# A change to a kernel

A Trainium2 kernel in raw Bass. Each change is traced through the code before it is run; then its result is given, and at the end why.

## The inputs

The reference program's inputs, by name, type and shape:

~~~text
x: float32 [8, 256, 1024]
ctx_4096: float32 [8, 256, 1024]
L0_attn_q_weight: float32 [1024, 1024]
L0_attn_q_scale: float32 [1024]
L0_attn_k_weight: float32 [256, 1024]
L0_attn_k_scale: float32 [256]
L0_attn_v_weight: float32 [256, 1024]
L0_attn_v_scale: float32 [256]
L0_attn_o_weight: float32 [1024, 1024]
L0_attn_o_scale: float32 [1024]
L0_xattn_Wq_d: float32 [1024, 128]
L0_xattn_W_qk: float32 [128, 1024]
L0_xattn_Wkv_d: float32 [1024, 64]
L0_xattn_Wv_u: float32 [64, 1024]
L0_ffn_U1: float32 [1024, 256]
L0_ffn_V1: float32 [256, 5504]
L0_ffn_U2: float32 [2752, 256]
L0_ffn_V2: float32 [256, 1024]
L0_ffn_b1: float32 [5504]
L0_ffn_b2: float32 [1024]
~~~

## The kernel

This version passes the check below. Parts that the changes do not touch are left out, as marked.

~~~python
from contextlib import ExitStack
import concourse.bass as bass
from concourse import mybir
F32 = mybir.dt.float32
F32R = mybir.dt.float32r
F16 = mybir.dt.float16
ALU = mybir.AluOpType
ACT = mybir.ActivationFunctionType
AX = mybir.AxisListType
BATCH, SEQ, D = 8, 256, 1024
P = 128
TOK = BATCH * SEQ
KB = D // P
GT = 512
NG = TOK // GT
TILES = GT // P
GB = GT // SEQ
QT = SEQ // P
HEADS, KV_HEADS = 32, 8
HD = D // HEADS
REP = HEADS // KV_HEADS
KVD = KV_HEADS * HD
KT = KVD // P
UH = GB * REP
HP = REP // 2
SUB = 3 * HD
XH, XD = 16, 64
XPAIRS = XH // 2
LQ = 128
XUH = GB * 2
INTER, RANK = 2752, 256
RB = RANK // P
FB = (INTER + P - 1) // P
FLAST = INTER - (FB - 1) * P
CB = 4
CHUNKS = (FB + CB - 1) // CB
LN_EPS = 1e-5
SIGN_EPS = 1e-8
PASSES = ((0, 0), (0, 1), (1, 0))
AHEAD = 3
LEAD = 2 * UH
Q_STACKS = 4
GROUP_HEADS = KV_HEADS * UH
SELF_UNITS = NG * KV_HEADS
SELF_HEADS = SELF_UNITS * UH
ON_SCALAR = (1, 3, 5, 7)
PT_RING, FOLD_RING = 8, 4
QB, VB, OB = KB, KB + KT, KB + 2 * KT
NSC = OB + KB
def attention_order(first, heads, side, lead):
    order = []
    for n in range(AHEAD):
        order.append(("score", first + n))
    order.append(("exp", first))
    for piece in lead:
        order += piece
    rest, finish = [], []
    for n in range(heads + 1):
        if n + AHEAD < heads:
            order.append(("score", first + n + AHEAD))
        if n < heads:
            order.append(("flip", first + n))
            if n + 1 < heads:
                order.append(("exp", first + n + 1))
            order.append(("evac", first + n))
        order += rest
        rest = []
        for piece in side.get(n, []):
            order.append(piece[0])
            rest += piece[1:]
        if finish:
            order += finish.pop(0)
        if n >= 1:
            m = n - 1
            if m % 2 == 1:
                order.append(("values", (first + m) // 2))
            if m % XUH == XUH - 1:
                unit = (first + m) // XUH
                order.append(("xend", unit))
                finish += [[("xcopy", unit)], [("xfin", unit), ("xfin_out", unit)]]
    late = rest
    for f in finish:
        late = late + f
    return order, late
def self_order():
    order = [("scales",), ("scales_out",)]
# ... lines 87 to 101 left out
    for k in range(len(items) + 1):
# ... lines 103 to 106 left out
        for _ in range(load_at.get(k, 0)):
            order.append(loads.pop(0))
    order += [("ones",)] + signs(3) + loads + [("wload", 5)]
    q_parts = lambda g, tq: [[("q", g, tq, c)] + ([("q_out", g, tq)] if c == KB - 1 else []) for c in range(KB)]
    key = lambda g, kt: [("k", g, kt), ("k_out", g, kt)]
    value = lambda g, i: [("v", g, i), ("v_out", g, i)]
    o_parts = lambda g, i: [[("o", g, i, 0)], [("o", g, i, 1), ("o_out", g, i)]]
    top = lambda U: [("top", U), ("top_out", U)]
    score = lambda g, i: ("pre", g * GROUP_HEADS + i)
    order += key(0, 0)
    for part in q_parts(0, 0):
        order += part
    order += [("row_v", 0), ("row_v_out", 0)] + value(0, 0) + value(0, 1)
    for c, part in enumerate(q_parts(0, 1)):
        order += part + [score(0, c)]
    order += flip_sign(3) + key(0, 1) + top(0) + signs(4) + [("wload", OB)]
    for c, part in enumerate(q_parts(0, 2)):
        order += part + [score(0, UH + c)]
    for part in q_parts(0, 3):
        order += part
    order += flip_sign(4)
    for g in range(NG):
        side = {}
        def put(i, *piece, side=side):
            side.setdefault(i, []).extend(piece)
        if g:
            for i in range(2 * TILES - 4, 2 * TILES):
                for part in o_parts(g - 1, i):
                    put(2 * (i - 4), *part)
        for tq in range(4, KB):
            for c, part in enumerate(q_parts(g, tq)):
                put((tq - 4) * UH + 2 + c, *part)
        if g == 0:
            for tq, at in ((5, 1), (6, 9), (7, 17)):
                put(at, *signs(tq))
                put(at + 4, *flip_sign(tq))
                if tq < 7:
                    put(at + 1, ("wload", tq + 1))
            for i, at in enumerate((3, 13, 21, 41, 44, 48, 52, 56)):
                put(at, ("abs", OB + i))
                put(at + 1, ("sign", OB + i))
# ... lines 148 to 150 left out
        if g + 1 < NG:
            for m, at in enumerate((7, 15, 23, 31) if g else (15, 20, 24, 31)):
                put(at, ("load", "x", g + 1, m))
                put(at + 5, ("norm", "x", g + 1, m))
# ... lines 155 to 157 left out
            chunks = [part for tq in range(3) for part in q_parts(g + 1, tq)]
            for c, part in enumerate(chunks):
                put(43 + c * 21 // len(chunks), *part)
        put(55, ("o_load", g, 0))
        if g + 1 < NG:
            put(57, ("o_load", g, 1))
        else:
            put(7, ("raw_load", 1))
            for m, at in enumerate((12, 16, 20, 36)):
                put(at, ("load", "c", 0, m))
            put(34, ("raw_split", 1))
            for m, at in enumerate((34, 36, 38, 42)):
                for h in range(2):
                    put(at + h, *turn("c", 0, m, h))
            for m, at in enumerate((38, 40, 44, 45)):
                put(at, ("load", "y", 0, m))
                put(at + 6, ("norm", "y", 0, m))
            for c in range(KB):
                put(46 + c, ("lowkv", 0, c))
            put(46 + KB - 1, ("lowkv_out", 0))
            for m in range(TILES):
                for h in range(2):
                    put(56 + 2 * m + h, *turn("y", 0, m, h))
            for i, at in ((0, 58), (2, 60), (3, 62)):
                put(at, ("raw_load", i))
        late = []
        ends = {}
        for i in range(GROUP_HEADS + 12):
            step = []
            if i < GROUP_HEADS:
                step.append(("tile", g * GROUP_HEADS + i))
            if i + LEAD < GROUP_HEADS:
                step.append(score(g, i + LEAD))
            if i % UH == 1 and i // UH + 1 < KV_HEADS:
                step += top(g * KV_HEADS + i // UH + 1)
            step += side.get(i, [])
            s = (g * GROUP_HEADS + i - 5) // 4
            if i >= 5 and (i - 5) % 4 == 0 and i - 5 < GROUP_HEADS + 4:
                if i >= 9:
                    step.append(("sums", s - 1))
                    if (s - 1) % GB:
                        for k, piece in enumerate(("sum_turn", "recip_turn", "finish")):
                            ends[i + 1 + k] = (piece, (s - 1) // GB)
                if i - 5 < GROUP_HEADS:
                    step += [("mix", s)] + ([("mix_out", s // GB)] if s % GB else [])
            if i in ends:
                step.append(ends[i])
            if i < GROUP_HEADS:
                order += step
            elif step:
                late.append(step)
        if g == 0:
            order += [("row_o", 0), ("row_o_out", 0), ("row_o", 1), ("row_o_out", 1)]
        if g + 1 < NG:
            n = g + 1
            order += key(n, 0) + late[0] + late[1] + key(n, 1) + late[2] + late[3]
            order += value(n, 0) + late[4] + value(n, 1) + late[5]
            stream = [part for i in range(4) for part in o_parts(g, i)]
            for c in range(UH):
                order += [score(n, 2 * c), score(n, 2 * c + 1)] + stream[c]
                if c == 3:
                    order += top(n * KV_HEADS) + [("o_load", g, 2)]
            order.append(("o_load", g, 3))
            for part in q_parts(n, 3):
                order += part
        else:
            order += late[0] + late[1] + [("raw_split", 0), ("o_load", g, 1)] + o_parts(g, 0)[0]
            order += late[2] + late[3] + late[4] + [("lowq", 0), ("lowq_out", 0), ("raw_split", 2)] + late[5]
            order += o_parts(g, 0)[1]
            for i in range(1, 2 * TILES):
                for part in o_parts(g, i):
                    order += part
                if i in (1, 3):
                    order.append(("o_load", g, i // 2 + 2))
                if i == 2:
                    order.append(("raw_split", 3))
                if i in (3, 4):
                    order += [("xq", 0, i - 3), ("xq_out", 0, i - 3)]
    return order
def cross_order():
    tile = lambda g, t: ("y", g, t) if t < TILES else ("c", g, t - TILES)
    load = lambda g, t: ("load", *tile(g, t))
    turn = lambda g, t, h: [("turn", *tile(g, t), h), ("split", *tile(g, t), h)]
    whole = lambda *piece: [piece, (piece[0] + "_out", *piece[1:])]
    low_kv = lambda g: [("lowkv", g, c) for c in range(KB)] + [("lowkv_out", g)]
    order = [("xg_load", 0, j) for j in range(XPAIRS)]
    late = []
    for g in range(NG):
        if g:
            order += whole("lowq", g) + late + whole("xq", g, 0) + whole("xq", g, 1) + low_kv(g)
        else:
            order += [load(1, t) for t in range(3)]
        for i in range(5):
            order += whole("vup", g, i)
        side = {}
# ... lines 253 to 268 left out
        if g + 1 == NG:
            for j in range(TILES):
                side.setdefault((3 + j) * XUH, []).append([("load", "z", 0, j)])
            for j in range(TILES):
                side.setdefault((4 + j) * XUH, []).append([("norm", "z", 0, j)])
        body, late = attention_order(g * XPAIRS * XUH, XPAIRS * XUH, side, lead)
        order += body
    return order + late
def ffn_order():
    turn = lambda g, i: [("turn", "z", g, i // 2, i % 2), ("split", "z", g, i // 2, i % 2)]
    order = [("u1_load", 0), ("u2_zero",)]
# ... lines 280 to 294 left out
    for g in range(NG):
# ... lines 296 to 301 left out
        if g + 1 < NG:
            for i, f in enumerate((5, 6, 7, 11)):
                plan[f].append([("load", "z", g + 1, i)])
                plan[f + 1].append([("norm", "z", g + 1, i)])
# ... lines 306 to 334 left out
ORDER = self_order() + [("phase", 2)] + cross_order() + [("phase", 3)] + ffn_order()
BANKED = {"scales": "scales_out", "sturn": "sevac", "turn": "split", "row_v": "row_v_out", "row_o": "row_o_out",
# ... lines 337 to 339 left out
CHUNKED = ("q", "o", "down", "lowkv")
def bank_uses():
    free, count, out = [(0, None), (1, None)], [0, 0], {}
    back = {v: k for k, v in BANKED.items()}
    for step in ORDER:
        if step[0] in BANKED and not (step[0] in CHUNKED and step[-1]):
            b, giver = free.pop(0)
            key = step[1:-1] if step[0] in CHUNKED else step[1:]
            out[(BANKED[step[0]], *key)] = (b, count[b], giver)
            count[b] += 1
        elif step[0] in back:
            free.append((out[step][0], step))
    return out
def ordinals(*kinds):
    return {step: i for i, step in enumerate(s for s in ORDER if s[0] in kinds)}
def row_buffers():
    out, before, last, count = {}, {}, {}, {"xin": 0, "xres": 0}
    for step in ORDER:
# ... lines 358 to 362 left out
        elif step[0] in ("o_load", "v2_load") or step in (("u1_load", 0), ("raw_load", 1)):
# ... lines 364 to 372 left out
        before[step] = last.get((ring, b))
        last[ring, b] = step
    return out, before
BANK_USE = bank_uses()
ROWS, ROWS_BEFORE = row_buffers()
SPLIT = ordinals("split")
NORM = ordinals("norm")
SIGN = ordinals("sign")
EVAC_SIGN = ordinals("sevac")
STACK = ordinals("k_out", "q_out")
XSTACK = ordinals("xq_out")
STORES = {}
# ... lines 385 to 390 left out
    def __init__(self, eng):
        self.eng, self.met = eng, {}
    def wait_ge(self, sem, value):
        if self.met.get(id(sem), 0) < value:
            self.eng.wait_ge(sem, value)
            self.met[id(sem)] = value
def as_f32(a):
    return a.bitcast(F32) if a.dtype == F32R else a
def build_program(nc, x, ctx_in, wq, qs, wk, ks, wv, vs, wo, os_, wq_d, w_qk, wkv_d, wv_u,
                  u1, v1, u2, v2, b1, b2, out):
    ctx = ExitStack()
    def sb(name, shape, dt, where=ctx):
        return where.enter_context(nc.sbuf_tensor(name, shape, dt))
    def semaphore(name):
        return ctx.enter_context(nc.semaphore(name))
    x1 = nc.dram_tensor("x1_scratch", [TOK, D], F32, kind="Internal").ap()
    x2 = nc.dram_tensor("x2_scratch", [TOK, D], F32, kind="Internal").ap()
# ... lines 408 to 416 left out
    ones = sb("ones", [P, P], F32, attn_mem)
# ... lines 418 to 435 left out
    OT = [sb("attnT_hi", [P, KB, GT], F16, mem), sb("attnT_lo", [P, KB, GT], F16, mem)]
# ... lines 437 to 448 left out
    PT = wide[0:PT_RING]
# ... lines 450 to 485 left out
    bank = [ctx.enter_context(nc.psum_tensor(f"bank{i}", [P, GT], F32)) for i in range(8)]
    tops, tiles, mixed, summed = bank[0:2], bank[2:4], bank[4], bank[5]
# ... lines 488 to 497 left out
    sem = {n: semaphore(n) for n in names}
    proj_full = [semaphore(f"proj{i}_full") for i in range(2)]
    evacuated = [semaphore(f"turned{i}_evacuated") for i in range(2)]
    landed = {"xin": [semaphore(f"xin{i}_landed") for i in range(3)],
              "xres": [semaphore(f"x_res{i}_landed") for i in range(2)]}
    stored = [semaphore(f"x_res{i}_stored") for i in range(2)]
    top_stacked = [semaphore(f"top_rows{i}_stacked") for i in range(2)]
    stacked = [semaphore(f"hi_lo{i}_stacked") for i in range(2)]
    xstacked = [semaphore(f"xhi_lo{i}_stacked") for i in range(2)]
    xg_landed = [semaphore(f"x_group{j}_landed") for j in range(XPAIRS)]
    x2_stored = [semaphore(f"x2_stored{j}") for j in range(XPAIRS)]
    iw_landed = [semaphore(f"inner_weights{c}_landed") for c in range(CHUNKS)]
    last_stored = [semaphore(f"last_out_stored{m}") for m in range(TILES)]
    def bank_of(*out_step):
        b, use, _ = BANK_USE[out_step]
        return proj[b], proj_full[b], use
# ... lines 514 to 520 left out
        if kind in ("row_v_out", "row_o_out"):
            return sem["row_copied"], 1 if kind == "row_v_out" else at[0] + 2
        if kind in ("k_out", "q_out"):
# ... lines 524 to 545 left out
    def bank_free(e, *out_step):
        giver = BANK_USE[out_step][2]
        if giver:
            e.wait_ge(*copied_out(*giver))
    def row_of(*load_step):
        ring, b, use = ROWS[load_step]
        return row_tile[ring][b], landed[ring][b], 16 * (use + 1)
# ... lines 553 to 565 left out
    def self_rows_used(e):
        _, full, use = bank_of("q_out", NG - 1, KV_HEADS - 1)
        e.wait_ge(full, use + 1)
    def query_stacks_used(e):
        uses = NG * (KT + KB) // 2
        for b in range(2):
            e.wait_ge(stacked[b], 48 * uses)
        e.wait_ge(sem["tiled"], SELF_HEADS - UH)
    def x1_ready(e, g):
        for m in range(TILES):
            e.wait_ge(*released(("o_load", g, m)))
    def turned_into(ph):
        return hT if ph == "x" else hT3 if ph == "z" else actT[ph]
    def group_turned(e, ph, g):
        e.wait_ge(sem["split_lo"], max(SPLIT["split", ph, g, m, 1] for m in range(TILES)) + 1)
    def turned_free(e, ph, g):
        if ph == "c" and g == 0:
            self_rows_used(e)
        if ph == "y" and g == 0:
            query_stacks_used(e)
        if g:
            last_use = {"x": ("q_out", g - 1, KV_HEADS - 1), "y": ("lowq_out", g - 1), "c": ("lowkv_out", g - 1),
                        "z": ("down_out", g - 1, RB - 1)}[ph]
            _, full, use = bank_of(*last_use)
            e.wait_ge(full, use + 1)
    def x_sums_of(n):
        b, r = divmod(n % XUH, 2)
        return [row_sums[n // XUH % 3][:, b * QT + a, r:r + 1] for a in range(QT)]
    def head_of(n):
        U, i = divmod(n, UH)
        return (*divmod(U, KV_HEADS), *divmod(i, REP))
    def weight_rows(idx):
        if idx < VB:
            tile = rows(wq, idx) if idx < QB else rows(wk, idx - QB)
            return tile.rearrange("(i d) n -> d i n", d=HD)
        if idx < OB:
            return rows(wv, idx - VB)
        return rows(wo, idx - OB)
    def sign_home(idx):
        return sWo[:, :, (idx - OB) * P:(idx - OB + 1) * P] if idx >= OB else sW[:, :, idx * P:(idx + 1) * P]
    def inner_gu(f, n):
        return v1_all[:, :, :, f * P:f * P + n].rearrange("p r s n -> p s r n")
    RAW_SPLIT = {1: 2, 0: 3, 2: 4, 3: 5}
    ROW_FIRST = {"v": (VB, KT), "o": (OB, KB)}
    row_numbers = {("v", 0): 0, ("o", 0): 1, ("o", 1): 2}
    diag_first = {("v", 0): 0, ("o", 0): KT, ("o", 1): KT + 4}
    def tensor_program(e):
        pe = e.eng
        for kind, *at in ORDER:
            if kind == "scales":
# ... lines 616 to 619 left out
                e.wait_ge(sem["scale_mixed"], 1)
                pe.transpose(J[:, NSC:2 * NSC], sc_mixed[:, :], ident[0:NSC, 0:NSC]).then_inc(full, 1)
            elif kind == "sturn":
                J, full, use = bank_of("sevac", *at)
# ... lines 624 to 655 left out
            elif kind == "k":
                g, kt = at
                J, full, use = bank_of("k_out", g, kt)
                group_turned(e, "x", g)
                e.wait_ge(sem["sign_set"], EVAC_SIGN["sevac", QB + kt] + 1)
                bank_free(e, "k_out", g, kt)
                for kb in range(KB):
                    for p in range(2):
                        t = pe.matmul(J[:, :], sW[:, kb, D + kt * P:D + (kt + 1) * P], hT[p][:, kb, :],
                                      start=kb == 0 and p == 0, stop=kb == KB - 1 and p == 1)
                t.then_inc(full, 1)
            elif kind == "v":
# ... lines 668 to 672 left out
                for i in range(2):
                    m = 2 * pair + i
                    for kb in range(KB):
                        for p in range(2):
                            t = pe.matmul(J[:, i * KVD:(i + 1) * KVD], hT[p][:, kb, m * P:(m + 1) * P],
                                          sW[:, kb, D + KVD:D + 2 * KVD],
                                          start=kb == 0 and p == 0, stop=kb == KB - 1 and p == 1)
                t.then_inc(full, 1)
            elif kind == "q":
# ... lines 682 to 687 left out
                for p in range(2):
                    t = pe.matmul(J[:, :], sW[:, kb, tq * P:(tq + 1) * P], hT[p][:, kb, :],
                                  start=kb == 0 and p == 0, stop=kb == KB - 1 and p == 1)
                if kb == KB - 1:
                    t.then_inc(full, 1)
            elif kind == "pre":
                n = at[0]
                g, tq, b, r = head_of(n)
                U = n // UH
                for step in (("q_out", g, tq), ("k_out", g, tq // (P // HD))):
                    s = STACK[step]
                    e.wait_ge(stacked[s % 2], 48 * (s // 2 + 1))
                if n > 1:
                    e.wait_ge(sem["pre_maxed"], n - 1)
                for a in range(QT):
                    t = pe.matmul(tops[n % 2][:, a * SEQ:(a + 1) * SEQ],
                                  qst[U % Q_STACKS][0:SUB, r, b * SEQ + a * P:b * SEQ + (a + 1) * P],
                                  kst[0:SUB, tq, b * SEQ:(b + 1) * SEQ], start=True, stop=True)
                t.then_inc(sem["pre_scored"], 1)
            elif kind == "top":
                U = at[0]
                J, full, use = bank_of("top_out", U)
                e.wait_ge(sem["pre_maxed"], (U + 1) * UH)
                bank_free(e, "top_out", U)
                pe.transpose(J[0:REP * GB * QT, 0:P], neg_top[U % 2][:, :, :, :].rearrange("p r b a -> p (r b a)"),
                             ident[:, :]).then_inc(full, 1)
            elif kind == "tile":
                m = at[0]
                U, i = divmod(m, UH)
                g, tq = divmod(U, KV_HEADS)
                b, (hp, kt) = i // 4, divmod(i % 4, QT)
                e.wait_ge(top_stacked[U % 2], 32 * (U // 2 + 1))
                e.wait_ge(sem["ones_set"], 1)
                if m > 1:
                    e.wait_ge(sem["tile_exped"], m - 1)
                pe.matmul(tiles[m % 2][:, :], kst[0:SUB + 2, tq, b * SEQ + kt * P:b * SEQ + (kt + 1) * P],
                          qst[U % Q_STACKS][0:SUB + 2, 2 * hp:2 * hp + 2, b * SEQ:(b + 1) * SEQ],
                          start=True, stop=True).then_inc(sem["tiled"], 1)
            elif kind == "mix":
                s = at[0]
                U, b = divmod(s, GB)
                g, tq = divmod(U, KV_HEADS)
                e.wait_ge(sem["v_set"], 2 * (g + 1))
                e.wait_ge(sem["tile_exped"], 4 * s + 4)
                if b == 0:
                    e.wait_ge(sem["mix_copied"], U)
                for kt in range(QT):
                    for r in range(REP):
                        t = pe.matmul(mixed[r * HD:(r + 1) * HD, b * SEQ:(b + 1) * SEQ],
                                      vall[:, b * QT + kt, tq * HD:(tq + 1) * HD],
                                      PT[(4 * s + r // 2 * QT + kt) % PT_RING][:, r % 2 * SEQ:(r % 2 + 1) * SEQ],
                                      start=kt == 0, stop=kt == QT - 1, tile_position=(0, r * HD))
                t.then_inc(sem["mixed"], 1)
            elif kind == "sums":
                s = at[0]
                U, b = divmod(s, GB)
                e.wait_ge(sem["consts"], 4)
                e.wait_ge(sem["folded"], 2 * s + 2)
                if b == 0:
                    e.wait_ge(sem["sum_turned"], U)
                for r in range(REP):
                    t = pe.matmul(summed[r * HD:(r + 1) * HD, b * SEQ:(b + 1) * SEQ], ones[:, 0:HD],
                                  fold[(2 * s + r // 2) % FOLD_RING][:, r % 2 * SEQ:(r % 2 + 1) * SEQ],
                                  start=True, stop=True, tile_position=(0, r * HD))
                t.then_inc(sem["summed"], 1)
            elif kind == "score":
                n = at[0]
                U = n // XUH
                g, j = divmod(U, XPAIRS)
                b, r = divmod(n % XUH, 2)
                S = scores[n % 3]
                s = XSTACK["xq_out", g, j]
                e.wait_ge(xstacked[s % 2], 64 * (s // 2 + 1))
                e.wait_ge(sem["ckv_lo"], g + 1)
                if n > 2:
                    e.wait_ge(sem["exped"], n - 2)
                else:
                    e.wait_ge(sem["pre_maxed"], SELF_HEADS)
                    e.wait_ge(sem["tile_exped"], SELF_HEADS)
                    e.wait_ge(sem["mix_copied"], SELF_UNITS)
                    e.wait_ge(sem["sum_turned"], SELF_UNITS)
                for a in range(QT):
                    for p in range(2):
                        t = pe.matmul(S[:, a * SEQ:(a + 1) * SEQ],
                                      xst[s % 3][:, r, b * SEQ + a * P:b * SEQ + (a + 1) * P],
                                      ckv[g % 2][:, p, b * SEQ:(b + 1) * SEQ], start=p == 0, stop=p == 1)
                t.then_inc(sem["scored"], 1)
            elif kind == "flip":
# ... lines 776 to 778 left out
                if n > 1:
                    e.wait_ge(evacuated[n % 2], n // 2)
                for kt in range(QT):
                    for qt in range(QT):
                        t = pe.transpose(T[:, kt * SEQ + qt * P:kt * SEQ + (qt + 1) * P],
                                         Pb[:, qt * SEQ + kt * P:qt * SEQ + (kt + 1) * P], ident[:, :])
                t.then_inc(sem["flipped"], 1)
            elif kind == "values":
                s = at[0]
                U, b = divmod(s, GB)
                g, j = divmod(U, XPAIRS)
                e.wait_ge(sem["xv_dve"], 4 * (g + 1))
                e.wait_ge(sem["xv_act"], 4 * (g + 1))
                if b == 0 and U:
                    e.wait_ge(sem["xcopied"], U)
                for kt in range(QT):
                    for r in range(2):
                        n = 2 * s + r
                        e.wait_ge(evacuated[n % 2], n // 2 + 1)
                        t = pe.matmul(attn[r * XD:(r + 1) * XD, b * SEQ:(b + 1) * SEQ],
                                      xv[:, b * QT + kt, (2 * j + r) * XD:(2 * j + r + 1) * XD],
                                      probT[n % 6][:, kt * SEQ:(kt + 1) * SEQ], start=kt == 0, stop=kt == QT - 1,
                                      tile_position=(0, r * XD))
                t.then_inc(sem["valued"], 1)
            elif kind == "o":
# ... lines 804 to 810 left out
                for tq in range(4 * c, 4 * c + 4):
                    for p in range(2):
                        t = pe.matmul(J[:, :], OT[p][:, tq, m * P:(m + 1) * P], sWo[:, tq, n * GT:(n + 1) * GT],
                                      start=tq == 0 and p == 0, stop=tq == KB - 1 and p == 1)
                if c == 1:
                    t.then_inc(full, 1)
            elif kind == "lowq":
                g = at[0]
                J, full, use = bank_of("lowq_out", g)
                group_turned(e, "y", g)
                e.wait_ge(sem["raw_lo"], RAW_SPLIT[0])
                bank_free(e, "lowq_out", g)
                for kb in range(KB):
                    for wp, ap in PASSES:
                        t = pe.matmul(J[:, :], wqd[wp][:, kb, :], actT["y"][ap][:, kb, :],
                                      start=kb == 0 and (wp, ap) == (0, 0), stop=kb == KB - 1 and wp == 1)
                t.then_inc(full, 1)
            elif kind == "lowkv":
# ... lines 829 to 834 left out
                for wp, ap in PASSES:
                    t = pe.matmul(J[:, :], wkv[wp][:, kb, :, :].rearrange("p c n -> p (c n)"), actT["c"][ap][:, kb, :],
                                  start=kb == 0 and (wp, ap) == (0, 0), stop=kb == KB - 1 and wp == 1)
                if kb == KB - 1:
                    t.then_inc(full, 1)
# ... lines 840 to 859 left out
            elif kind == "xfin":
                U = at[0]
# ... lines 862 to 867 left out
            elif kind == "b1":
                J, full, use = bank_of("b1_out")
                e.wait_ge(sem["b1_landed"], 64)
                bank_free(e, "b1_out")
                pe.transpose(J[:, 0:2 * FB], b1_rows[0:2 * FB, 0:P], ident[0:2 * FB, 0:2 * FB]).then_inc(full, 1)
            elif kind == "down":
                g, r, c = at
# ... lines 875 to 885 left out
            elif kind == "gu":
                g, f = at
                W = g * FB + f
                e.wait_ge(sem["iw_lo"], W + 1)
                e.wait_ge(sem["p_lo"], RB * (g + 1))
                for s in range(2):
                    G = bank[(2 * W + s) % 4]
                    if W > 1:
                        e.wait_ge(sem["silu"] if s == 0 else sem["inner"], W - 1)
                    for r in range(RB):
                        for wp, ap in PASSES:
                            t = pe.matmul(G[:, :], v1s[W % 3][wp][:, s, r, :], pT[g % 2][ap][:, r, :],
                                          start=r == 0 and (wp, ap) == (0, 0), stop=r == RB - 1 and wp == 1)
                    t.then_inc(sem["gate_up"], 1)
            elif kind == "z":
                g, f = at
                W = g * FB + f
                e.wait_ge(sem["inner_lo"], W + 1)
                e.wait_ge(sem["dw_lo"], W + 1)
                if f == 0 and g:
                    e.wait_ge(sem["z_lo"], RB * g)
                for r in range(RB):
                    for wp, ap in PASSES:
                        t = pe.matmul(z_banks[r][:, :], u2s[W % 3][wp][:, r, :], inner_hl[W % 2][:, ap, :],
                                      start=f == 0 and (wp, ap) == (0, 0), stop=f == FB - 1 and wp == 1,
                                      skip_group_check=True)
                t.then_inc(sem["z_done"], 1)
            elif kind == "y":
# ... lines 914 to 919 left out
                for r in range(RB):
                    for wp, ap in PASSES:
                        t = pe.matmul(J[:, :], zT[ap][:, r, m * P:(m + 1) * P], v2s[wp][:, r, n * GT:(n + 1) * GT],
                                      start=r == 0 and (wp, ap) == (0, 0), stop=r == RB - 1 and wp == 1)
                t.then_inc(full, 1)
    def scalar_program(e):
        act = e.eng
        for kind, *at in ORDER:
# ... lines 928 to 946 left out
                J, full, use = bank_of("split", *at)
                hi = turned_into(ph)[0][:, 4 * half:4 * half + 4, m * P:(m + 1) * P]
                turned_free(e, ph, g)
                e.wait_ge(full, use + 1)
                act.activation(hi, J[:, :].rearrange("p (k n) -> p k n", k=4), ACT.Copy).then_inc(sem["split_hi"], 1)
            elif kind in ("k_out", "q_out"):
                J, full, use = bank_of(kind, *at)
                s = STACK[(kind, *at)]
                idx = at[1] + (QB if kind == "k_out" else 0)
                e.wait_ge(full, use + 1)
                e.wait_ge(sem["chan"], SIGN["sign", idx] + 1)
                if s > 1:
                    e.wait_ge(stacked[s % 2], 48 * (s // 2))
                act.activation(hl[s % 2][:, 0, :], J[:, :], ACT.Copy, scale=chan[:, idx:idx + 1]).then_inc(
                    sem["stack_hi"], 1)
            elif kind == "top_out":
                U = at[0]
                J, full, use = bank_of("top_out", U)
                e.wait_ge(full, use + 1)
                if U > 1:
                    e.wait_ge(top_stacked[U % 2], 32 * (U // 2))
                act.activation(top_rows[U % 2][:, 0, :], J[0:REP * GB * QT, 0:P], ACT.Copy).then_inc(sem["top_hi"], 1)
            elif kind == "tile":
                m = at[0]
                e.wait_ge(sem["tiled"], m + 1)
                if m >= PT_RING:
                    e.wait_ge(sem["mixed"], (m - PT_RING) // 4 + 1)
                    e.wait_ge(sem["folded"], (m - PT_RING) // 2 + 1)
                act.activation(PT[m % PT_RING][:, :], tiles[m % 2][:, :], ACT.Exp).then_inc(sem["tile_exped"], 1)
            elif kind == "mix_out":
                U = at[0]
                e.wait_ge(sem["mixed"], GB * (U + 1))
                if U:
                    e.wait_ge(sem["attn_out"], U)
                act.activation(OTs_self[:, :], mixed[:, :], ACT.Copy).then_inc(sem["mix_copied"], 1)
            elif kind == "exp":
                n = at[0]
                U = n // XUH
                S, Pb, mx = scores[n % 3], prob[n % 3], neg_max[n % 4]
                if n % XUH == 0 and U > 2:
                    e.wait_ge(sem["xrecip"], U - 2)
                e.wait_ge(sem["maxed"], n + 1)
                if n > 2:
                    e.wait_ge(sem["flipped"], n - 2)
                for a, total in enumerate(x_sums_of(n)):
                    t = act.activation(Pb[:, a * SEQ:(a + 1) * SEQ], S[:, a * SEQ:(a + 1) * SEQ], ACT.Exp,
                                       bias=mx[:, a:a + 1], accum_out=total)
                t.then_inc(sem["exped"], 1)
            elif kind == "evac":
                n = at[0]
                if n % 8 in ON_SCALAR:
                    e.wait_ge(sem["flipped"], n + 1)
                    if n > 5:
                        e.wait_ge(sem["valued"], (n - 6) // 2 + 1)
                    act.activation(probT[n % 6][:, :], turned[n % 2][:, :], ACT.Copy).then_inc(evacuated[n % 2], 1)
            elif kind == "phase":
                phase_done(e, at[0])
            elif kind == "raw_split":
                i = at[0]
                buf, land, count = row_of("raw_load", i)
# ... lines 1007 to 1012 left out
                else:
# ... lines 1014 to 1017 left out
                    act.activation(hi, buf[:, :], ACT.Copy).then_inc(sem["raw_hi"], 1)
            elif kind in ("lowq_out", "lowkv_out"):
                g = at[0]
                J, full, use = bank_of(kind, g)
                e.wait_ge(full, use + 1)
                if kind == "lowq_out":
                    if g == 0:
                        e.wait_ge(sem["summed"], GB * SELF_UNITS)
                    if g:
                        _, full, use = bank_of("xq_out", g - 1, XPAIRS - 1)
# ... lines 1028 to 1035 left out
            elif kind == "xq_out":
# ... lines 1037 to 1041 left out
                else:
                    e.wait_ge(sem["summed"], GB * SELF_UNITS)
                    e.wait_ge(sem["mixed"], GB * SELF_UNITS)
                act.activation(xhl[s % 2][:, 0, :], J[:, :], ACT.Copy, scale=XD ** -0.5).then_inc(sem["xstack_hi"], 1)
            elif kind == "vup_out" and at[1] % 2:
                g, i = at
                J, full, use = bank_of("vup_out", g, i)
                e.wait_ge(full, use + 1)
                if g:
                    e.wait_ge(sem["valued"], g * XPAIRS * GB)
                t = act.activation(xv[:, i // 2, GT:2 * GT], J[:, :], ACT.Copy)
                t.then_inc(sem["xv_act"], 1)
            elif kind == "xcopy":
                U = at[0]
                e.wait_ge(sem["valued"], (U + 1) * GB)
                if U > 1:
                    _, full, use = bank_of("xfin_out", U - 2)
# ... lines 1059 to 1072 left out
            elif kind == "iw":
                g, f = at
                W = g * FB + f
# ... lines 1076 to 1082 left out
            elif kind == "dw":
                g, f = at
                W = g * FB + f
# ... lines 1086 to 1092 left out
            elif kind == "gu":
                g, f = at
                W = g * FB + f
# ... lines 1096 to 1113 left out
    def iw_total(c):
        return 16 * (3 if (c + 1) * CB * P <= INTER else 4)
    def phase_done(e, phase):
        if phase == 2:
            e.wait_ge(sem["attn_lo"], SELF_UNITS)
            e.wait_ge(sem["attn_out"], SELF_UNITS)
            e.wait_ge(sem["o_dve"], 2 * 2 * TILES * NG)
            e.wait_ge(sem["mixed"], SELF_UNITS * GB)
            e.wait_ge(sem["summed"], SELF_UNITS * GB)
        else:
            e.wait_ge(sem["xadded"], NG * XPAIRS)
            e.wait_ge(sem["xnormed"], NG * XPAIRS)
            for j in range(XPAIRS):
                e.wait_ge(x2_stored[j], 16 * NG)
    def vector_program(e):
        dve = e.eng
        for kind, *at in ORDER:
            if kind == "scales":
                e.wait_ge(sem["scale_landed"], 64)
                dve.tensor_copy(sc_mixed[:, :].rearrange("p (d i) -> p d i", d=HD),
                                sc_rows[:, :].rearrange("p (i d) -> p d i", d=HD)).then_inc(sem["scale_mixed"], 1)
            elif kind == "scales_out":
                J, full, use = bank_of("scales_out")
# ... lines 1137 to 1223 left out
            elif kind == "v_out":
# ... lines 1225 to 1229 left out
                if g:
                    e.wait_ge(sem["mixed"], g * KV_HEADS * GB)
                t = dve.tensor_tensor(vall[:, 2 * pair:2 * pair + 2, :], J[:, :].rearrange("p (o n) -> p o n", o=2),
                                      cvb, ALU.mult)
# ... lines 1234 to 1236 left out
            elif kind == "pre":
                n = at[0]
                g, tq, b, r = head_of(n)
                U = n // UH
# ... lines 1241 to 1246 left out
            elif kind == "top_out":
                U = at[0]
# ... lines 1249 to 1253 left out
            elif kind == "sum_turn":
                U = at[0]
                e.wait_ge(sem["summed"], GB * (U + 1))
                e.wait_ge(sem["recip"], U)
                dve.transpose(sum_cols[:, :], summed[:, :]).then_inc(sem["sum_turned"], 1)
                e.wait_ge(sem["sum_turned"], U + 1)
                e.wait_ge(sem["recip_set"], U)
                dve.reciprocal(recip[:, :], sum_cols[:, :].rearrange("p (a b) -> p a b", b=32)[:, :, 0]).then_inc(
                    sem["recip"], 1)
            elif kind == "recip_turn":
                U = at[0]
# ... lines 1265 to 1331 left out
            elif kind == "vup_out" and at[1] % 2 == 0:
# ... lines 1333 to 1335 left out
                if g:
                    e.wait_ge(sem["valued"], g * XPAIRS * GB)
                t = dve.tensor_copy(xv[:, i // 2, 0:GT], J[:, :])
                t.then_inc(sem["xv_dve"], 1)
            elif kind == "xend":
                U = at[0]
# ... lines 1342 to 1345 left out
            elif kind == "xfin_out":
                U = at[0]
# ... lines 1348 to 1381 left out
            elif kind == "dw":
                g, f = at
                W = g * FB + f
# ... lines 1385 to 1387 left out
            elif kind == "gu":
                g, f = at
                W = g * FB + f
# ... lines 1391 to 1402 left out
                    dve.tensor_tensor(zT[1][:, r, :], z_banks[r][:, :], zT[0][:, r, :].bitcast(F32),
                                      ALU.subtract).then_inc(sem["z_lo"], 1)
            elif kind == "y_out":
                g, i = at
                m, n = divmod(i, 2)
                j = g * 2 * TILES + i
                J, full, use = bank_of("y_out", g, i)
                buf, land, count = row_of("y_load", g, m)
                xs = buf[:, n * GT:(n + 1) * GT]
                e.wait_ge(land, count)
                e.wait_ge(sem["b2_landed"], 16)
                dve.tensor_tensor(xs, xs, b2_all[:, n * GT:(n + 1) * GT], ALU.add).then_inc(sem["y_dve"], 1)
                e.wait_ge(full, use + 1)
                e.wait_ge(sem["y_dve"], 2 * j + 1)
                t = dve.tensor_tensor(xs, J[:, :], xs, ALU.add)
                t.then_inc(sem["y_dve"], 1)
    def gpsimd_program(e):
        pool = e.eng
        pool.memset(ident[:, :], 0.0).then_inc(sem["consts"], 1)
        e.wait_ge(sem["consts"], 1)
        pool.affine_select(out=ident[:, :], in_=ident[:, :], compare_op=ALU.not_equal, fill=1.0, base=0,
                           pattern=[[-1, P]], channel_multiplier=1).then_inc(sem["consts"], 1)
        e.wait_ge(sem["consts"], 2)
        pool.tensor_copy(ident16[:, :], ident[:, :]).then_inc(sem["consts"], 1)
        pool.memset(ones[:, :], 1.0).then_inc(sem["consts"], 1)
        pool.memset(neg_half[:, :], -0.5).then_inc(sem["consts"], 1)
        for kind, *at in ORDER:
            if kind == "tile" and at[0] % 2:
                f = at[0] // 2
                e.wait_ge(sem["tile_exped"], 2 * f + 2)
                if f >= FOLD_RING:
                    e.wait_ge(sem["summed"], (f - FOLD_RING) // 2 + 1)
                pool.tensor_tensor(fold[f % FOLD_RING][:, :], PT[2 * f % PT_RING][:, :], PT[(2 * f + 1) % PT_RING][:, :],
                                   ALU.add).then_inc(sem["folded"], 1)
            elif kind == "norm":
                k = NORM[(kind, *at)]
                buf, land, count = row_of("load", *at)
                st = bn[k % 2]
                e.wait_ge(sem["ln_stat"], 3 * k + 3)
                e.wait_ge(sem["consts"], 5)
                pool.tensor_tensor(st[:, 15:16], st[:, 14:15], neg_half[:, :], ALU.pow).then_inc(sem["ln_pow"], 1)
                e.wait_ge(sem["ln_pow"], k + 1)
                pool.tensor_scalar(buf[:, :], buf[:, :], st[:, 12:13], st[:, 15:16], ALU.add, ALU.mult).then_inc(
                    sem["ln_done"], 1)
            elif kind == "finish":
                U = at[0]
                g, tq = divmod(U, KV_HEADS)
                e.wait_ge(sem["recip_set"], U + 1)
                e.wait_ge(sem["mix_copied"], U + 1)
                e.wait_ge(sem["attn_lo"], U)
                pool.tensor_tensor(OTn[:, :], OTs_self[:, :], R_sb[:, :], ALU.mult).then_inc(sem["attn_out"], 1)
                e.wait_ge(sem["attn_out"], U + 1)
                if g and tq == 0:
                    _, full, use = bank_of("o_out", g - 1, 2 * TILES - 1)
                    e.wait_ge(full, use + 1)
# ... lines 1458 to 1464 left out
            elif kind == "xfin_out":
                U = at[0]
# ... lines 1467 to 1482 left out
            elif kind == "iw":
                g, f = at
                W = g * FB + f
# ... lines 1486 to 1495 left out
    def sync_program(e):
        sp = e.eng
        reload = []
        for kind, *at in ORDER:
            if kind == "scales":
                for src, n, to in ((qs, KB, 0), (ks, KT, QB), (vs, KT, VB), (os_, KB, OB)):
                    sp.dma_start(sc_rows[to:to + n, :], src.rearrange("(a b) -> a b", b=P)).then_inc(
                        sem["scale_landed"], 16)
            elif kind in ("wload", "load", "o_load", "u1_load", "v2_load", "y_load"):
                step = (kind, *at)
                buf, land, count = row_of(*step)
# ... lines 1507 to 1510 left out
                elif kind == "load":
                    ph, g, m = at
                    if ph == "y":
                        e.wait_ge(*released(("o_load", g, m)))
                    elif ph == "z":
                        for j in range(XPAIRS):
                            e.wait_ge(x2_stored[j], 16 * (g + 1))
                    src = {"x": x, "y": x1, "c": ctx_in, "z": x2}[ph]
                    sp.dma_start(buf[:, :], rows(src, g * TILES + m)).then_inc(land, 16)
                elif kind == "o_load":
                    sp.dma_start(buf[:, :], rows(x, at[0] * TILES + at[1])).then_inc(land, 16)
                elif kind == "u1_load":
# ... lines 1523 to 1531 left out
            elif kind == "k_out":
# ... lines 1533 to 1535 left out
                if g:
                    e.wait_ge(sem["tiled"], g * GROUP_HEADS)
                for part, homes in ((0, (0, 1)), (1, (2,))):
                    e.wait_ge(sem["stack_hi"] if part == 0 else sem["stack_lo"], s + 1)
# ... lines 1540 to 1542 left out
            elif kind == "q_out":
                g, tq = at
                U = g * KV_HEADS + tq
# ... lines 1546 to 1554 left out
            elif kind == "top_out":
                U = at[0]
# ... lines 1557 to 1591 left out
            elif kind == "xq_out":
# ... lines 1593 to 1597 left out
                else:
                    e.wait_ge(sem["attn_lo"], SELF_UNITS)
                for part in range(2):
                    e.wait_ge(sem["xstack_hi"] if part == 0 else sem["xstack_lo"], s + 1)
# ... lines 1602 to 1604 left out
            elif kind == "xfin_out":
                U = at[0]
# ... lines 1607 to 1649 left out
        for b in range(2):
            e.wait_ge(stored[b], 16 * max(STORES[s] for s in STORES if ROWS[s][1] == b and s[:2] != ("y_load", NG - 1)))
        for m in range(TILES):
            e.wait_ge(last_stored[m], 16)
    with nc.Block() as block:
        @block.sync
        def _(eng):
            sync_program(Port(eng))
        @block.tensor
        def _(eng):
            tensor_program(Port(eng))
        @block.scalar
        def _(eng):
            scalar_program(Port(eng))
        @block.vector
        def _(eng):
            vector_program(Port(eng))
        @block.gpsimd
        def _(eng):
            gpsimd_program(Port(eng))
    ctx.close()
_INS = ["x", "ctx_4096", "L0_attn_q_weight", "L0_attn_q_scale", "L0_attn_k_weight", "L0_attn_k_scale",
# ... lines 1672 to 1674 left out
def kernel(**inputs):
# ... lines 1676 to 1680 left out
    for name in _INS:
# ... lines 1682 to 1685 left out
        args.append(nc.dram_tensor(f"in_{name}", a.shape, mybir.dt.from_np(a.dtype), kind="ExternalInput").ap())
    args.append(nc.dram_tensor("out", (TOK, D), F32, kind="ExternalOutput").ap())
# ... lines 1688 to 1691 left out
~~~

## The check

Each version is built for the chip and then run in the instruction-level simulator with its race detector on. The run must end, and the outputs must be finite and agree with the reference within bounds. A version can fail by a data race, a semaphore race, a deadlock, NaN or inf, wrong values, a read of memory that it has not written, or a refusal by the build. The simulator fills memory that was never written with NaN and refuses most reads of bytes that still belong to an earlier tile. The race detector takes semaphore waits and drains, with what follows from them, as order. Queue order serves between TensorE's matmuls and transposes, except in the row-tile case below; on another engine it does not order a compute instruction's write after an earlier compute instruction's read, whatever the distance. It also counts as data races, when nothing orders them, two engines on one PSUM bank and 32-partition quadrant, reads included; two matmuls from different row tiles of one tiling mode into one bank and quadrant; and two Pool instructions in which different Q7 cores both read or both write the same 16 partitions, the cores being counted from each operand's start partition. A wait on an engine's compute instruction covers its earlier compute instructions. Most reads of SBUF or PSUM bytes last written under another tensor's name are refused, padding included.

## Change 1, to the kernel above

~~~diff
--- before.py
+++ after.py
@@ -45,6 +45,7 @@
 SELF_HEADS = SELF_UNITS * UH
 ON_SCALAR = (1, 3, 5, 7)
 PT_RING, FOLD_RING = 8, 4
+UNFOLDED = (SELF_UNITS - 4) * GB
 QB, VB, OB = KB, KB + KT, KB + 2 * KT
 NSC = OB + KB
 def attention_order(first, heads, side, lead):
@@ -193,13 +194,16 @@
             step += side.get(i, [])
             s = (g * GROUP_HEADS + i - 5) // 4
             if i >= 5 and (i - 5) % 4 == 0 and i - 5 < GROUP_HEADS + 4:
-                if i >= 9:
-                    step.append(("sums", s - 1))
-                    if (s - 1) % GB:
-                        for k, piece in enumerate(("sum_turn", "recip_turn", "finish")):
-                            ends[i + 1 + k] = (piece, (s - 1) // GB)
+                ready = [s - 1] if i >= 9 and s - 1 < UNFOLDED else []
                 if i - 5 < GROUP_HEADS:
                     step += [("mix", s)] + ([("mix_out", s // GB)] if s % GB else [])
+                    if s >= UNFOLDED:
+                        ready.append(s)
+                for n in ready:
+                    step.append(("sums", n))
+                    if n % GB:
+                        for k, piece in enumerate(("sum_turn", "recip_turn", "finish")):
+                            ends[i + 1 + k] = (piece, n // GB)
             if i in ends:
                 step.append(ends[i])
             if i < GROUP_HEADS:
@@ -221,8 +225,8 @@
             for part in q_parts(n, 3):
                 order += part
         else:
-            order += late[0] + late[1] + [("raw_split", 0), ("o_load", g, 1)] + o_parts(g, 0)[0]
-            order += late[2] + late[3] + late[4] + [("lowq", 0), ("lowq_out", 0), ("raw_split", 2)] + late[5]
+            order += late[0] + [("raw_split", 0), ("o_load", g, 1)] + o_parts(g, 0)[0]
+            order += late[1] + late[2] + [("lowq", 0), ("lowq_out", 0), ("raw_split", 2)] + late[3]
             order += o_parts(g, 0)[1]
             for i in range(1, 2 * TILES):
                 for part in o_parts(g, i):
@@ -742,9 +746,18 @@
                 s = at[0]
                 U, b = divmod(s, GB)
                 e.wait_ge(sem["consts"], 4)
-                e.wait_ge(sem["folded"], 2 * s + 2)
                 if b == 0:
                     e.wait_ge(sem["sum_turned"], U)
+                if s >= UNFOLDED:
+                    e.wait_ge(sem["tile_exped"], 4 * s + 4)
+                    for kt in range(QT):
+                        for r in range(REP):
+                            t = pe.matmul(summed[r * HD:(r + 1) * HD, b * SEQ:(b + 1) * SEQ], ones[:, 0:HD],
+                                          PT[(4 * s + r // 2 * QT + kt) % PT_RING][:, r % 2 * SEQ:(r % 2 + 1) * SEQ],
+                                          start=kt == 0, stop=kt == QT - 1, tile_position=(0, r * HD))
+                    t.then_inc(sem["summed"], 1)
+                    continue
+                e.wait_ge(sem["folded"], 2 * s + 2)
                 for r in range(REP):
                     t = pe.matmul(summed[r * HD:(r + 1) * HD, b * SEQ:(b + 1) * SEQ], ones[:, 0:HD],
                                   fold[(2 * s + r // 2) % FOLD_RING][:, r % 2 * SEQ:(r % 2 + 1) * SEQ],
@@ -971,7 +984,10 @@
                 e.wait_ge(sem["tiled"], m + 1)
                 if m >= PT_RING:
                     e.wait_ge(sem["mixed"], (m - PT_RING) // 4 + 1)
-                    e.wait_ge(sem["folded"], (m - PT_RING) // 2 + 1)
+                    if m - PT_RING < 4 * UNFOLDED:
+                        e.wait_ge(sem["folded"], (m - PT_RING) // 2 + 1)
+                    else:
+                        e.wait_ge(sem["summed"], (m - PT_RING) // 4 + 1)
                 act.activation(PT[m % PT_RING][:, :], tiles[m % 2][:, :], ACT.Exp).then_inc(sem["tile_exped"], 1)
             elif kind == "mix_out":
                 U = at[0]
@@ -1427,7 +1443,7 @@
         pool.memset(ones[:, :], 1.0).then_inc(sem["consts"], 1)
         pool.memset(neg_half[:, :], -0.5).then_inc(sem["consts"], 1)
         for kind, *at in ORDER:
-            if kind == "tile" and at[0] % 2:
+            if kind == "tile" and at[0] % 2 and at[0] < 4 * UNFOLDED:
                 f = at[0] // 2
                 e.wait_ge(sem["tile_exped"], 2 * f + 2)
                 if f >= FOLD_RING:
~~~

### Trace

1. The hunks, in order.
- `UNFOLDED = (SELF_UNITS - 4) * GB`: NG = 4, SELF_UNITS = 32, GB = 2, so 56.
- `self_order`, inner step: `sums` moves behind `mix`/`mix_out`. Values of s from 56 up get `sums s` in the same step as `mix s`, and `ends` moves with them.
- `self_order`, last group's tail: indexes `late[0]` to `late[3]` in place of `late[0]` to `late[5]`.
- Tensor `sums`: for s >= 56, accumulates from `PT` over kt into bank 5 (`summed`), waiting on `tile_exped` and not on `folded`.
- Scalar `tile`: the guard on a PT slot's old contents becomes `summed` for old tiles from 224 up.
- Pool `tile`: no fold for tiles from 224 up.

2. Is the tail list long enough? In the last group (g = 3), s = (192 + i - 5) // 4.
- s = 61 falls at i = 57, with ends at 58, 59 and 60.
- s = 62 falls at i = 61; it is even and has no ends.
- s = 63 falls at i = 65, with ends at 66, 67 and 68.
- At i = 69, s = 64: s - 1 = 63 is not below 56, so `ready` is empty, and the mix test 64 < 64 is false.

No printed `put` reaches i >= 64. The late steps are therefore i = 65 (mix, mix_out, sums), 66, 67 and 68, which is four entries matching indexes 0 to 3. For g < 3 the list is still 64, 65, 69, 70, 71, 72, so six entries. The indexing agrees.

3. Are the new matmuls correct in operands and PSUM? PT index `(4*s + r//2*QT + kt) % 8` is the one used by `mix`. `ones[:, 0:HD]` is the stationary operand, as in the fold path. For each r the output is `summed[r*32:(r+1)*32, b*256:...]`, one quadrant. Its start at kt = 0 and its accumulation at kt = 1 are in the same quadrant and columns. The other b half's group has already closed, so clearing has_written bits over the bank leaves its data alone; the Trainium skill's PSUM page says that only the bits are cleared. All tiles have row position 0, so no two row tiles meet in a bank. `ones` is covered by `consts >= 4`. The sum of two PT tiles equals the former fold apart from rounding.

4. Is a PT slot overwritten before `sums` has read it? For tile m = 232 the old tile is 224, and 4*56 = 224, so the `else` branch is taken: `summed >= (224)//4 + 1 = 57`, which is `sums 56`. For m = 231 the old tile is 223, with `folded >= 112`, the last fold (f = 111). Pool stops at tile 223, so `folded` ends at 112. The fold path's last demand, s = 55, is 2*55 + 2 = 112. The data side is closed.

5. Can `sums 56` proceed where it now stands? It has b = 0 and U = 28, so the line `e.wait_ge(sem["sum_turned"], U)` asks for 28. The increment to 28 comes from `sum_turn` of unit 27 on VectorE, since units 0 to 27 give 28 increments. The question is where that entry sits in ORDER.

6. The boundary step is i = 37 of g = 3: (37 - 5) % 4 = 0 and s = (192 + 32) // 4 = 56.
- `ready = [55]`, since i >= 9 and 55 < 56.
- `("mix", 56)` is added; 56 % 2 = 0, so there is no mix_out.
- 56 >= UNFOLDED, so `ready` becomes [55, 56].
- The step emits `("sums", 55)`, then `("sums", 56)`.
- 55 is odd, so `ends[38] = ("sum_turn", 27)`, `ends[39]` is the recip_turn and `ends[40]` the finish.

Unit 27's `sum_turn` is thus listed one step after `sums 56`. An entry later in ORDER does not by itself stop another engine, so what VectorE must do before it matters.

7. Step i = 38 is built as follows: `("tile", 230)`; then, because 38 + LEAD = 38 + 16 = 54 < 64, `score(3, 54)` = `("pre", 246)`; then the side entries, among them `turn("c", 0, 2, ...)` and `turn("c", 0, 1, ...)` pieces; and last, through `if i in ends`, `("sum_turn", 27)`. VectorE walks the same ORDER, so it meets `("pre", 246)` before `("sum_turn", 27)`.

8. What does VectorE need at `("pre", 246)`? Its body past the first lines is left out. The printed TensorE side shows the handshake: TensorE fills `tops[n % 2]` and increments `pre_scored`, then for later scores waits `sem["pre_maxed"], n - 1`. VectorE's maximum of score 246 reads what TensorE writes at `("pre", 246)`, so it must follow that matmul. TensorE reaches `("pre", 246)` only at i = 38, behind `sums 56` at i = 37.

9. The cycle in numbers:
- TensorE stands at `sums 56` with `sum_turned` at 27, needing 28.
- VectorE stands at `pre 246` with `pre_scored` at 246 (scores 0 to 245, the last at i = 37), needing 247.
- `sum_turn 27` sits behind `pre 246`, and `pre 246`'s matmul sits behind `sums 56`.

Could `sum_turned` reach 28 another way? Only `dve.transpose(sum_cols..., summed...)` in `sum_turn` increments it. Could TensorE skip ahead? The skill lets only weight loads be pulled forward, not matmuls past a blocked semaphore wait.

10. Did the earlier code have this cycle? There `sums 55` stood at i = 37 and `sums 56` at i = 41, with `sum_turn 27` between them at i = 38, so VectorE could pass. The change at i = 37 removes that gap.

11. Other boundaries. `sums 58` stands at i = 45 and needs `sum_turned >= 29`; `sum_turn 28` is at i = 42, so it is free. For g < 3, `sums` still trails by one s, and an even `sums s` never shares a step with the odd one before it. Moving it behind `mix` adds no wait of this kind: `mix` waits on `tile_exped`, `v_set` and `mix_copied`. Only the 55/56 seam closes a cycle.

12. Weighing: PT reuse, PSUM groups, legality and late indexing all close. The seam is independent of timing: two fixed instruction streams wait for each other on every schedule. VectorE's exact wait line at `pre` is unseen, but the data flow requires it. The forecast is a hang in the last self-attention group.

Verdict before the run: it deadlocks (chance of passing: 4 in 100).

### Result

The version deadlocked.

~~~text
DeadlockException: Deadlock detected!
simulate(): machine quiescent with 43 timeline(s) still parked — deadlock:
  core 0 I-11538: parked on SemWait { wait: SyncWait { sync_type: semaphore, id: 126, ant_name: Some("tiled"), wait_mode: sem_ge_imm, wait_value: Some(231), wait_reg: None }, receive_overhead_ns: 4 }
  core 0 I-14784: parked on SemWait { wait: SyncWait { sync_type: semaphore, id: 122, ant_name: Some("pre_scored"), wait_mode: sem_ge_imm, wait_value: Some(247), wait_reg: None }, receive_overhead_ns: 7 }
  core 0 I-17524: parked on SemWait { wait: SyncWait { sync_type: semaphore, id: 134, ant_name: Some("recip_set"), wait_mode: sem_ge_imm, wait_value: Some(28), wait_reg: None }, receive_overhead_ns: 8 }
  core 0 I-4984: parked on SemWait { wait: SyncWait { sync_type: semaphore, id: 132, ant_name: Some("sum_turned"), wait_mode: sem_ge_imm, wait_value: Some(28), wait_reg: None }, receive_overhead_ns: 29 }
[cut]
~~~

## Trying a fix

Steps 6 to 9 of the trace found this fault: TensorE's parked `sum_turned` 28 is `sums 56`, VectorE's `pre_scored` 247 is `pre 246`, and both stand ahead of `sum_turn 27`. ScalarE's `tiled` 231 and the `recip_set` 28 wait follow; the message is cut.

~~~diff
--- before.py
+++ after.py
@@ -195,8 +195,8 @@
             s = (g * GROUP_HEADS + i - 5) // 4
             if i >= 5 and (i - 5) % 4 == 0 and i - 5 < GROUP_HEADS + 4:
-                ready = [s - 1] if i >= 9 and s - 1 < UNFOLDED else []
+                ready = [s - 1] if i >= 9 and s - 1 <= UNFOLDED else []
                 if i - 5 < GROUP_HEADS:
                     step += [("mix", s)] + ([("mix_out", s // GB)] if s % GB else [])
-                    if s >= UNFOLDED:
+                    if s > UNFOLDED:
                         ready.append(s)
                 for n in ready:
~~~

At i = 37 only `sums 55` remains; `sum_turn 27` follows at 38, and `sums 56` and `sums 57` share i = 41. All four units stay unfolded. The new risk is ScalarE holding `tile 232` until `summed` reaches 57, but TensorE first needs its exponential at `tile 234`, i = 42. Every s is emitted once and the late list keeps four entries. Left-out waits on the reordered tail are the remaining doubt. Chance of passing: 88 in 100.

The patched version passed the check.

The run confirms that the cycle at i = 37 is gone and that the rest passes the check; the patched version was not run on a chip. It cures the fault: `sums 56` moves to i = 41, its place before the change, still reading `PT` directly, so all four units stay unfolded. It gives up only having `sums 56` in the same step as `mix 56`. Setting `UNFOLDED` to 57 would also part the two sums, but would fold s = 56.

## Why change 1 failed

The deciding rule comes from the code: each engine walks `ORDER` and stops at its waits, so a step that frees a buffer must not stand, on its own engine, behind a step that needs work which the blocked engine issues only after its wait. Before the change, the lag of `sums` by one s, four values of i, kept `sum_turn 27` ahead of `sums 56`. The skill's hang page names unsatisfiable semaphore waits as a cause of hangs, so a chip would hang too (not run).

The trace in hindsight. The forecast was right, by the real cause; steps 6 to 9 decided it. One detail is false. Step 7 puts "`turn("c", 0, 2, ...)` and `turn("c", 0, 1, ...)` pieces" at i = 38. By `put(at + h, *turn("c", 0, m, h))` with at = 36 for m = 1, that tile's halves are at 36 and 37; only tile 2's first half is at 38. The conclusion does not rest on it. Step 8 rested on VectorE's left-out `pre` lines; the parked `pre_scored` 247 settles that wait.

To carry over. When a change moves a producer's next step earlier in a shared order, check at the seam between the old and new schedule that the step which frees its buffer precedes it in the list, or at least that nothing before that step on its engine needs work that the blocked engine issues only after its wait.
